# A change to a kernel

A Trainium2 kernel in Tile. Each change is traced through the code before it is run; then its result is given, and at the end why.

## The inputs

From the reference program:

~~~python
kernel_name = 'mk_conv_attn_hybrid_d2_conv_nhwc256_8cb289'
~~~

The reference program's inputs, by name, type and shape:

~~~text
x: float32 [8, 32, 32, 256]
L0_conv_conv_w: float32 [3, 3, 256, 192]
L0_conv_conv_b: float32 [192]
L0_conv_qkv_w: float32 [256, 192]
L0_conv_qkv_b: float32 [192]
L0_conv_attn_w: float32 [64, 64]
L0_conv_attn_b: float32 [64]
L0_conv_key_rel_w: float32 [63, 8]
L0_conv_key_rel_h: float32 [63, 8]
L1_attn_W_q: float32 [256, 128]
L1_attn_W_k: float32 [256, 128]
L1_attn_W_v: float32 [256, 128]
L1_attn_W_o: float32 [128, 256]
L1_attn_b_o: float32 [256]
L1_ffn_Wr: float32 [256, 8]
L1_ffn_br: float32 [8]
L1_ffn_W1: float32 [8, 256, 512]
L1_ffn_b1: float32 [8, 512]
L1_ffn_W2: float32 [8, 512, 256]
L1_ffn_b2: float32 [8, 256]
L1_ffn_gamma: float32 [256]
L1_ffn_beta: float32 [256]
~~~

## The kernel

This version passes the check below. Parts that the changes do not touch are left out, as marked.

~~~python
import math
from collections import deque
from contextlib import ExitStack
import concourse.bass as bass
import concourse.tile as tile
from concourse import mybir
from concourse._compat import with_exitstack
from concourse.masks import make_identity
FP = mybir.dt.float32
FR = mybir.dt.float32r
I32 = mybir.dt.int32
AF = mybir.ActivationFunctionType
ALU = mybir.AluOpType
AX = mybir.AxisListType
PSUM = bass.MemoryType.PSUM
P = 128
B, HH, WW, C = 8, 32, 32, 256
S = HH * WW
NT = S // P
KC = C // P
NH, DH, DK = 8, 8, 64
HG = 4
NG = NH // HG
CO = C - DK
U = 128
E, F = 8, 512
NF = F // P
TOPK = 2
IB = 256
R_M, R_Y = 32, 96
NIB = IB // P
GSIZE = 8
# ... lines 33 to 59 left out
):
# ... lines 61 to 63 left out
    const = ctx.enter_context(tc.tile_pool(name="const", bufs=1))
# ... lines 65 to 69 left out
    ident = const.tile([P, P], FP, tag="ident", name="ident")
# ... lines 71 to 82 left out
        nc.scalar.activation(y, y, AF.Exp, scale=-0.5)
# ... lines 84 to 87 left out
    def layer_stats(pool, st, mv, n, eps):
        for i in range(n):
            nc.vector.bn_aggr(mv[:, i, :], st[:, i : i + 1, :])
        rsqrt(pool, mv[:, 0:n, 1], eps)
    with ExitStack() as ph:
# ... lines 93 to 99 stand in the diff
        def load_image(b):
            t = work.tile([P, NT, C], FP, tag="T", name="T", bufs=2)
            for g in range(2):
                nc.sync.dma_start(
                    out=t[:, 4 * g : 4 * g + 4, :], in_=xt[b, g * 512 : g * 512 + 512].rearrange("(p k) c -> p k c", k=4)
                )
# ... lines 106 to 124 stand in the diff
        rawc = rawc.rearrange("p (a b n) -> p b a n", a=3, b=3)
        convw = wp.tile([P, 6, 3 * KC, CO], FP, tag="convw", name="convw")
        cw = convw.rearrange("p j (a k) o -> p j a (k o)", k=KC)
        nc.scalar.mul(cw[:, 0], rawc[:, 0], 0.25)
# ... lines 129 to 148 left out
        for kc in range(KC):
# ... lines 150 to 156 left out
        kqb = wp.tile([P, 1], FP, tag="kqb", name="kqb")
        nc.vector.tensor_copy(kqb, pkb[:, 0:1])
        kqs = wp.tile([P, 1], FP, tag="kqs", name="kqs")
# ... lines 160 to 168 left out
        wqkv1 = wp.tile([P, 3, KC, U], FP, tag="wqkv1", name="wqkv1")
# ... lines 170 to 177 left out
        gavg = wp.tile([P, P // GSIZE, GSIZE], FP, tag="gavg", name="gavg")
# ... lines 179 to 181 left out
        gavg = gavg.rearrange("p g d -> p (g d)")
# ... lines 183 to 188 left out
        rel = []
        M = 2 * HH - 1
        for n, table in (("h", key_rel_h), ("w", key_rel_w)):
# ... lines 192 to 198 left out
            tab = pt_tile(f"tab{n}")
            base, bd = tab[:, 0:M], tab[:, 512 : 512 + M * HG]
            nc.vector.tensor_copy(base, pt[:, 0:M])
            if n == "w":
# ... lines 203 to 205 left out
                base = steps
# ... lines 207 to 215 left out
        bhs, bws = rel
        KM = wp.tile([P, NH, S], FR, tag="KM", name="KM")
# ... lines 218 to 231 left out
        KMb = KM.bitcast(FP)
# ... lines 233 to 235 left out
        vkh = vk[:, :, 0 : NH * (DH + 1)].rearrange("p j (h d) -> p j h d", d=DH + 1)
        nc.gpsimd.memset(vkh[:, :, :, DH : DH + 1], 1.0)
        kds = [drw.tile([2, DK, S], FP, tag=f"kd{i}", name=f"kd{i}") for i in range(2)]
        fds = [[drw.tile([96 * HG, S], FP, tag=f"fd{i}{g}", name=f"fd{i}{g}") for g in range(NG)] for i in range(2)]
        fys = [[drw.tile([2, P, S], FP, tag=f"fy{i}{g}", name=f"fy{i}{g}") for g in range(NG)] for i in range(2)]
# ... lines 241 to 247 left out
        class Fill:
# ... lines 249 to 256 left out
            def send(self, us):
                self.step()
                self.left += us
                while self.dense and self.left > 0:
                    cost = next(self.dense[0], None)
                    if cost is None:
                        self.dense.popleft()
                    else:
                        self.left -= cost
                        self.owed -= cost
                self.left = min(self.left, 0.0)
            def add(self, work, cost):
                self.dense.append(work)
                self.owed += cost
            def finish(self):
                while self.chains or self.dense:
                    self.send(1e9)
# ... lines 274 to 302 stand in the diff
            nc.vector.tensor_tensor(dm, dm, var, ALU.add)
# ... lines 304 to 339 stand in the diff
            kd = kds[b % 2]
# ... lines 341 to 347 stand in the diff
                        pv[:, j, :],
                        lhsT=base[kc][:, j * P : (j + 1) * P],
                        rhs=qkvw[:, kc, 2 * DK : 3 * DK],
# ... lines 351 to 364 stand in the diff
                [base[kc].rearrange("p (y q k) -> p k y q", q=NQ, k=4)[:, r] for kc in range(KC)] for r in range(4)
            )
            def inner(j, kc, q=slice(0, NQ)):
                return V[j][:, kc, NQ : NQ + HH * NQ].rearrange("p (y q) -> p y q", q=NQ)[:, :, q]
            def dve(out, a, f, b, op=ALU.add):
                nc.vector.scalar_tensor_tensor(out, a, f, b, ALU.mult, op)
            def pool(out, a, b, op):
                nc.gpsimd.tensor_tensor(out, a, b, op)
# ... lines 373 to 402 stand in the diff
                for i in range(4):
                    nc.sync.dma_start(
                        out=qs.bitcast(FP)[32 * i : 32 * i + 32, g],
                        in_=kqb_[DK + 32 * g : DK + 32 * g + 32, i // 2, :],
                    )
            fd = fds[b % 2]
            for g in range(NG):
                for c in range(2):
                    nc.sync.dma_start(
                        out=fd[g].rearrange("(l c p) s -> c p l s", c=2, p=32)[c, :, 0:2],
                        in_=kqb_[DK + 32 * g : DK + 32 * g + 32],
                    )
            for g in range(NG):
                nc.gpsimd.tensor_copy(
# ... lines 417 to 437 stand in the diff
                        rhs=src[:, :, i * 32 : (i + 1) * 32],
# ... lines 439 to 471 stand in the diff
            for i, j in enumerate(pair):
                for dy in range(3):
                    for kc in range(KC):
# ... lines 475 to 487 left out
            else:
# ... lines 489 to 498 left out
                else:
                    for k in range(4):
                        nc.vector.scalar_tensor_tensor(
                            Tg[:, k], sd[k % 2], float(2**k), Tg[:, k], ALU.mult, ALU.add
                        )
            yield 0.36
        class Unit:
# ... lines 506 to 512 stand in the diff
                    nc.sync.dma_start(out=self.Fb[0 : R_M + 64, a], in_=fd[:, :, cols])
                for l in range(2):
                    r = R_Y + 16 * l
                    for a in range(2):
                        nc.sync.dma_start(
# ... lines 518 to 551 stand in the diff
                nc.vector.tensor_copy(mb, pm[0:8])
                for h in range(HG):
                    nc.sync.dma_start(
                        out=self.Fb[R_M : R_M + 33 : 32, :, h],
                        in_=mb.bitcast(FP)[h : 2 * HG : HG].unsqueeze(1).to_broadcast([2, 2, 512]),
                    )
            def weigh(self, j, hl):
                if j not in self.pts:
                    self.pts[j] = pt_tile("PT").rearrange("p (h s) -> p h s", h=HG)
                st = st_tile("st")
                nc.tensor.matmul(
                    st,
                    lhsT=KM[:, self.g * HG + hl, j * P : (j + 1) * P],
                    rhs=self.F[:, j // 4, hl, :],
                    start=True,
# ... lines 567 to 573 stand in the diff
                for hl in range(HG):
                    nc.tensor.matmul(
                        self.po[32 * hl : 32 * hl + 32, :],
                        lhsT=vk[:, j, (self.g * HG + hl) * (DH + 1) : (self.g * HG + hl) * (DH + 1) + 32],
                        rhs=pt[:, hl, :],
                        start=j == 0,
                        stop=j == NT - 1,
                    )
                if j == NT - 1:
# ... lines 583 to 589 stand in the diff
                        self.os[:, i : 512 : 4],
                        ident,
                    )
                pav = pa.rearrange("p (i h c) -> p i h c", i=4, h=HG)
                rc = work.tile([P, 4, HG, 1], FP, tag="rc", name="rc")
                nc.vector.reciprocal(rc, pav[:, :, :, DH : DH + 1])
                nc.vector.tensor_tensor(
                    at[:, self.half * 4 : self.half * 4 + 4, self.g * 32 : self.g * 32 + 32].rearrange(
                        "p i (h d) -> p i h d", d=DH
                    ),
                    pav[:, :, :, 0:DH],
                    rc.to_broadcast([P, 4, HG, DH]),
                    ALU.mult,
# ... lines 603 to 661 stand in the diff
                        pv[:, j, :],
                        lhsT=sec.nT[:, kc, t * P : (t + 1) * P],
                        rhs=wqkv1[:, 2, kc, :],
                        start=kc == 0,
                        stop=kc == KC - 1,
                    )
# ... lines 668 to 756 stand in the diff
                    self.turn()
            def turn(self):
                blk, i, pr = self.scored.pop(0)
                for c in range(2):
                    tp = st_tile("tp").rearrange("p (j t) -> p j t", j=4)
# ... lines 762 to 764 left out
                    dst = blk.pt[:, c * 4 : c * 4 + 4, i * P : (i + 1) * P]
# ... lines 766 to 773 left out
            def drain(self, ahead):
                while self.scored:
                    self.turn()
                    ahead(2)
                while self.turned:
                    self.turned.pop(0).finish()
# ... lines 780 to 830 stand in the diff
                            pa[:, i, :], lhsT=os[:, i * P : (i + 1) * P], rhs=wo, start=True, stop=True
                        )
                    for i in range(NIB):
# ... lines 834 to 837 left out
                for i in range(NIB):
                    it = ib * NIB + i
                    att.scores(blk, i, sec.qk[:, 0, it * P : (it + 1) * P], sec.qk[:, 1], blk.rs, 1.0 / math.sqrt(U))
# ... lines 841 to 847 stand in the diff
            layer_stats(work, sums.pop(b), mv2[:, b], NT, 1e-5)
            shift = work.tile([P, 2, NT], FP, tag="shift", name="shift")
            nc.vector.tensor_tensor(shift[:, 0, :], mv2[:, b, :, 0], mv2[:, b, :, 1], ALU.mult)
# ... lines 851 to 863 stand in the diff
            yield None
# ... lines 865 to 871 stand in the diff
                )
            nc.vector.tensor_copy(meanT[:, :, b], pmt[:, 0:KC])
            del T[b]
            yield None
        with tc.manual_schedule():
            nc.scalar.preload_act_table_set(LNEXP)
# ... lines 878 to 898 stand in the diff
    fw = ctx.enter_context(tc.tile_pool(name="fw", bufs=2))
    work = ctx.enter_context(tc.tile_pool(name="fwork", bufs=2))
    ps_t = ctx.enter_context(tc.tile_pool(name="ps_t", bufs=2, space=PSUM))
# ... lines 902 to 922 left out
        return small.tile(shape, FP, tag=name, name=name)
    plog = ps_t.tile([P, 512], FP, tag="t", name="plog")
    for kc in range(KC):
# ... lines 926 to 933 left out
        nc.scalar.activation(dst, d, AF.Exp, accum_out=s)
# ... lines 935 to 1007 left out
    def load_image(b):
        t = work.tile([P, NT, C], FP, tag="T2", name="T2")
        nc.sync.dma_start(out=t, in_=Td[b])
        return t
# ... lines 1012 to 1027 left out
    nxt = load_experts(0)
    tn = load_image(0)
    for b in range(B):
        ws, Tb = nxt, tn
        if b + 1 < B:
            tn = load_image(b + 1)
            nxt = load_experts(b + 1)
# ... lines 1035 to 1040 left out
        for kc in range(KC):
            for q in range(2):
                tp = ps_t.tile([P, 4, P], FP, tag="t", name="tp2")
                for j in range(4):
                    nc.tensor.transpose(tp[:, j, :], n2[:, q * 4 + j, kc * P : (kc + 1) * P], ident)
                dst = n2T[:, kc, q * 512 : (q + 1) * 512]
                src = tp.rearrange("p j t -> p (j t)")
# ... lines 1048 to 1052 left out
        for q in range(2):
# ... lines 1054 to 1069 left out
            st = work.tile([P, 4, 6], FP, tag="fst", name="fst")
            mv = work.tile([P, 4, 2], FP, tag="fmv", name="fmv")
# ... lines 1072 to 1124 left out
def kernel(**inputs):
# ... lines 1126 to 1132 left out
    for name in _INS:
        a = _np.ascontiguousarray(inputs[name])
        arrays[f"in_{name}_dram"] = a
        args.append(nc.dram_tensor(f"in_{name}_dram", a.shape, _mybir.dt.from_np(a.dtype), kind="ExternalInput").ap())
    for i, (shape, dtype) in enumerate(_OUTS):
        dt = _mybir.dt.from_np(_np.dtype(dtype))
        args.append(nc.dram_tensor(f"out_{i}_dram", shape, dt, kind="ExternalOutput").ap())
# ... lines 1140 to 1143 left out
~~~

## The check

Each version is built for the chip and then run in the instruction-level simulator with its race detector on. The run must end, and the outputs must be finite and agree with the reference within bounds. A version can fail by a data race, a semaphore race, a deadlock, NaN or inf, wrong values, a read of memory that it has not written, or a refusal by the build. The simulator fills memory that was never written with NaN and refuses most reads of bytes that still belong to an earlier tile. Tile gives a tile its slot at its first write; tiles of one tag take their slots in the order in which the code first writes them, while other ready work may be reordered; a deadlock over slots is found when the kernel is built.

## Change 1, to the kernel above

~~~diff
--- before.py
+++ after.py
@@ -93,7 +93,7 @@
         wp = ph.enter_context(tc.tile_pool(name="wp", bufs=1))
         work = ph.enter_context(tc.tile_pool(name="work", bufs=1))
         drw = ph.enter_context(tc.tile_pool(name="drw", bufs=1, space=bass.MemoryType.DRAM))
-        ps_lg = ph.enter_context(tc.tile_pool(name="ps_lg", bufs=2, space=PSUM))
+        ps_lg = ph.enter_context(tc.tile_pool(name="ps_lg", bufs=4, space=PSUM))
         ps_st = ph.enter_context(tc.tile_pool(name="ps_st", bufs=2, space=PSUM))
         ps_mi = ph.enter_context(tc.tile_pool(name="ps_mi", bufs=1, space=PSUM))
         ps_po = ph.enter_context(tc.tile_pool(name="ps_po", bufs=1, space=PSUM))
@@ -106,19 +106,21 @@
             return t
         T = {0: load_image(0)}
         def lg_tile(name):
-            return ps_lg.tile([P, 2, 512], FP, tag="lg", name=name)
+            return ps_lg.tile([P, 512], FP, tag="lg", name=name)
         def st_tile(name):
             return ps_st.tile([P, 512], FP, tag="st", name=name)
         def mi_tile(name):
             return ps_mi.tile([P, 512], FP, tag="mi", name=name)
         def pt_tile(name, dt=FP):
             return work.tile([P, 2048], dt, tag="pt", name=name, bufs=3)
-        def f_tile(name, dt=FR):
-            return work.tile([P, 2, HG, 512], dt, tag="F", name=name, bufs=3)
+        def f_tile(name, place, dt=FR):
+            return work.tile([P, 2, HG, 512], dt, tag=f"F{place}", name=name)
+        def b_tile(name, dt=FP):
+            return work.tile([P, S], dt, tag="b", name=name, bufs=3)
         qkvw = wp.tile([P, KC, 3 * DK], FP, tag="qkvw", name="qkvw")
         raww = pt_tile("raww")[:, 0 : KC * 3 * DK].rearrange("p (k o) -> p k o", k=KC)
         nc.scalar.dma_start(out=raww, in_=qkv_w.rearrange("(k p) o -> p k o", p=P))
-        rawc = f_tile("rawc", FP).rearrange("p a h s -> p (a h s)")[:, 0 : 9 * KC * CO]
+        rawc = f_tile("rawc", 2, FP).rearrange("p a h s -> p (a h s)")[:, 0 : 9 * KC * CO]
         nc.scalar.dma_start(
             out=rawc.rearrange("p (m o) -> p m o", o=CO), in_=conv_w.rearrange("a b (k p) o -> p (a b k) o", p=P)
         )
@@ -274,29 +276,24 @@
         fill = Fill()
         ready = {}
         def normalise(b):
-            st = work.tile([P, KC, 2, 6], FP, tag="gst", name="gst")
-            mv = work.tile([P, KC, 2], FP, tag="gmv", name="gmv")
-            def turned(kc):
+            st = work.tile([P, KC, 2, 6], FP, tag="lst", name="gst")
+            mv = work.tile([P, KC, 2], FP, tag="lmv", name="gmv")
+            def turned(kc, g):
                 tp = lg_tile("tpx")
-                for j in range(NT):
-                    nc.tensor.transpose(
-                        tp[:, j // 4, j % 4 : 512 : 4],
-                        T[b][:, j, kc * P : (kc + 1) * P],
-                        ident,
-                    )
+                for k in range(4):
+                    nc.tensor.transpose(tp[:, k:512:4], T[b][:, 4 * g + k, kc * P : (kc + 1) * P], ident)
                 return tp
             for kc in range(KC):
-                tp = turned(kc)
-                for q in range(2):
-                    nc.vector.bn_stats(st[:, kc, q, :], tp[:, q, :])
+                for g in range(2):
+                    nc.vector.bn_stats(st[:, kc, g, :], turned(kc, g))
+                    yield None
                 nc.vector.bn_aggr(mv[:, kc, :], st[:, kc].rearrange("p q s -> p (q s)"))
-                yield None
             mean, var = mv[:, :, 0:1], mv[:, :, 1:2]
             yield None
             pm = lg_tile("pm")
-            nc.tensor.matmul(pm[:, 0, 0:KC], lhsT=gavg, rhs=mv[:, :, 0], start=True, stop=True)
+            nc.tensor.matmul(pm[:, 0:KC], lhsT=gavg, rhs=mv[:, :, 0], start=True, stop=True)
             gm = work.tile([P, KC, 1], FP, tag="gm", name="gm")
-            nc.vector.tensor_copy(gm[:, :, 0], pm[:, 0, 0:KC])
+            nc.vector.tensor_copy(gm[:, :, 0], pm[:, 0:KC])
             dm = work.tile([P, KC, 1], FP, tag="dm", name="dm")
             nc.vector.tensor_tensor(dm, mean, gm, ALU.subtract)
             nc.vector.tensor_tensor(dm, dm, dm, ALU.mult)
@@ -304,36 +301,40 @@
             yield None
             yield None
             pv = lg_tile("pv")
-            nc.tensor.matmul(pv[:, 0, 0:KC], lhsT=gavg, rhs=dm[:, :, 0], start=True, stop=True)
+            nc.tensor.matmul(pv[:, 0:KC], lhsT=gavg, rhs=dm[:, :, 0], start=True, stop=True)
             gr = work.tile([P, KC], FP, tag="gr", name="gr")
-            nc.vector.tensor_copy(gr, pv[:, 0, 0:KC])
+            nc.vector.tensor_copy(gr, pv[:, 0:KC])
             rsqrt(work, gr, 1e-5)
-            base = [
-                work.tile([P, S], FP, tag="v1", name="base"),
-                work.tile([P, S], FP, tag="pr", name="base", bufs=2),
-            ]
-            for kc in range(KC):
-                tp = turned(kc)
-                nc.vector.tensor_scalar(
-                    base[kc], tp.rearrange("p a s -> p (a s)"), gm[:, kc, :], gr[:, kc : kc + 1], ALU.subtract, ALU.mult
-                )
-                yield None
+            for _ in range(3):
+                yield None
+            base = [b_tile("base") for kc in range(KC)]
+            for g in range(2):
+                for kc in range(KC):
+                    nc.vector.tensor_scalar(
+                        base[kc][:, g * 512 : g * 512 + 512],
+                        turned(kc, g),
+                        gm[:, kc, :],
+                        gr[:, kc : kc + 1],
+                        ALU.subtract,
+                        ALU.mult,
+                    )
+                    yield None
             nc.gpsimd.tensor_tensor(T[b], T[b], l0b.to_broadcast([P, NT, C]), ALU.add)
-            kq = work.tile([P, S], FP, tag="pr", name="kq", bufs=2)
+            kq = b_tile("kq")
             kqh = work.tile([P, 2, S], FR, tag="kqh", name="kqh")
             kqb_ = kqh.bitcast(FP)
-            pk = lg_tile("pk")
             for q in range(2):
+                pk = lg_tile("pk")
                 for kc in range(KC):
                     nc.tensor.matmul(
-                        pk[:, q, :],
+                        pk,
                         lhsT=qkvw[:, kc, 0 : 2 * DK],
                         rhs=base[kc][:, 512 * q : 512 * (q + 1)],
                         start=kc == 0,
                         stop=kc == KC - 1,
                     )
                 c = slice(q * 512, (q + 1) * 512)
-                nc.vector.tensor_scalar(kq[:, c], pk[:, q, :], kqb, kqs, ALU.add, ALU.mult)
+                nc.vector.tensor_scalar(kq[:, c], pk, kqb, kqs, ALU.add, ALU.mult)
                 nc.scalar.copy(kqh[:, 0, c], kq[:, c])
                 nc.gpsimd.tensor_tensor(kqh[:, 1, c], kq[:, c], kqh[:, 0, c], ALU.subtract)
                 yield None
@@ -341,7 +342,10 @@
             nc.sync.dma_start(out=kd.rearrange("l p s -> p l s"), in_=kqb_[0:DK])
             ready[b] = kqb_
             yield None
-            pv = lg_tile("pvv")[:, 0].rearrange("p (j c) -> p j c", c=DK)
+            while b > 0 and (done[b - 1] < NT or not may_query.get(b)):
+                yield None
+            qs, qx = queries(b)
+            pv = mi_tile("pvv").rearrange("p (j c) -> p j c", c=DK)
             for j in range(NT):
                 for kc in range(KC):
                     nc.tensor.matmul(
@@ -351,14 +355,19 @@
                         start=kc == 0,
                         stop=kc == KC - 1,
                     )
-                if j == 3:
+                if j % 2:
                     yield None
             v0[b] = work.tile([P, NT, DK], FP, tag="v0", name="v0")
             nc.vector.tensor_tensor(v0[b], pv, vb.unsqueeze(1).to_broadcast([P, NT, DK]), ALU.add)
             yield None
-            while b > 0 and done[b - 1] < NT:
-                yield None
             yield from combine(b, base)
+            yield from features(b, qs, qx)
+            yield None
+            yield None
+            yield None
+            units[b, 0] = Unit(b, 0)
+            yield None
+        may_query, units = {}, {}
         v0 = {}
         def combine(b, base):
             d0, d1, d2, d3 = (
@@ -373,30 +382,30 @@
             for kc in range(KC):
                 dve(inner(5, kc), d1[kc], -4.0, d3[kc])
                 dve(inner(0, kc), d0[kc], -4.0, d2[kc])
-            for kc in range(KC):
                 pool(inner(1, kc), inner(5, kc), inner(0, kc), ALU.add)
                 pool(inner(2, kc), inner(5, kc), inner(0, kc), ALU.subtract)
-            for kc in range(KC):
                 pool(inner(0, kc), d3[kc], d1[kc], ALU.subtract)
                 pool(inner(5, kc), d2[kc], d0[kc], ALU.subtract)
+                yield None
             done[b] = 0
             fill.add(convolve_pair(b, 0, (1, 2)), 12 * 0.36)
             yield None
+            yield None
             h, t = slice(1, NQ), slice(0, NQ - 1)
             for kc in range(KC):
-                yield None
                 dve(inner(3, kc), inner(5, kc), 2.0, inner(0, kc))
                 dve(inner(4, kc), inner(5, kc), -2.0, inner(0, kc))
+                yield None
                 dve(inner(5, kc), inner(5, kc), -4.0, d2[kc], ALU.subtract)
                 dve(inner(0, kc), d1[kc], -4.0, inner(0, kc))
                 dve(inner(0, kc, h), d3[kc][:, :, t], 4.0, inner(0, kc, h))
                 pool(inner(5, kc, t), inner(5, kc, t), d0[kc][:, :, h], ALU.add)
+                yield None
             for g, pair in ((0, (3, 4)), (0, (0, 5)), (1, (1, 2)), (1, (3, 4)), (1, (0, 5))):
                 fill.add(convolve_pair(b, g, pair), 12 * 0.36)
-            yield None
         def queries(b):
             kqb_ = ready.pop(b)
-            scr = f_tile("scr").rearrange("p w h s -> p (w h s)")
+            scr = f_tile("scr", b % 2).rearrange("p w h s -> p (w h s)")
             qs = scr[:, 0 : 2 * S].rearrange("p (g s) -> p g s", g=NG)
             qx = scr[:, 2 * S : 4 * S].rearrange("p (g s) -> p g s", g=NG)
             for g in range(NG):
@@ -417,21 +426,18 @@
                     qx[:, g].rearrange("p (x y) -> p y x", y=HH), qs[:, g].rearrange("p (y x) -> p y x", x=WW)
                 )
             return qs, qx
-        def keys(b):
+        def keys(b, g):
+            hs = slice(g * HG, (g + 1) * HG)
             for i in range(4):
                 nc.sync.dma_start(
-                    out=KMb[8 * i : 8 * i + 8], in_=kds[b % 2][i % 2].rearrange("(d h) s -> d h s", h=NH)
+                    out=KMb[8 * i : 8 * i + 8, hs],
+                    in_=kds[b % 2][i % 2].rearrange("(d h) s -> d h s", h=NH)[:, hs],
                 )
         def features(b, qs, qx):
-            turned = [
-                work.tile([P, 2, S], FR, tag="kqh", name="rel"),
-                pt_tile("rel", FR).rearrange("p (l s) -> p l s", l=2),
-            ]
-            for which, half in ((1, 0), (1, 1), (0, 0), (0, 1)):
-                pr = lg_tile("prel").rearrange("p a (i g s) -> p (a i) g s", g=NG, s=32)
-                tab, src = ((bhs, qs), (bws, qx))[which]
-                for n in range(16):
-                    i = half * 16 + n
+            def piece(tab, src, q):
+                pr = lg_tile("prel").rearrange("p (i g s) -> p i g s", g=NG, s=32)
+                for n in range(8):
+                    i = q * 8 + n
                     nc.tensor.matmul(
                         pr[:, n],
                         lhsT=tab[:, (WW - 1 - i) * HG : (2 * WW - 1 - i) * HG],
@@ -439,33 +445,39 @@
                         start=True,
                         stop=True,
                     )
-                    if n == 7:
-                        yield None
-                if which == 0:
-                    rows = pt_tile("rel", FR).rearrange("p (g l s) -> p g l s", g=NG, l=2)
+                return pr
+            for q in range(4):
+                pr = piece(bhs, qs, q).rearrange("p i g s -> p g i s")
+                r = b_tile("rel", FR).rearrange("p (l g s) -> p l g s", l=2, g=NG)
+                hi, lo = (r[:, l].rearrange("p g (i s) -> p g i s", s=32) for l in range(2))
+                nc.scalar.copy(hi, pr)
+                nc.vector.tensor_tensor(lo, pr, hi, ALU.subtract)
                 for g in range(NG):
-                    if which == 0:
-                        ps = pr[:, :, g, :]
-                        hi, lo = (rows[:, g, l].rearrange("p (y x) -> p y x", x=WW) for l in range(2))
-                    else:
-                        ps = pr[:, :, g, :].rearrange("p x y -> p y x")
-                        hi, lo = (
-                            turned[g][:, l].rearrange("p (y x) -> p y x", x=WW)[:, :, half * 16 : half * 16 + 16]
-                            for l in range(2)
-                        )
+                    nc.sync.dma_start(
+                        out=fys[b % 2][g][:, :, q * 256 : q * 256 + 256].rearrange("l p s -> p l s"),
+                        in_=r.bitcast(FP)[:, :, g],
+                    )
+                yield None
+            whole = work.tile([P, 2, S], FR, tag="kqh", name="rel")
+            turned = [[whole[:, l] for l in range(2)], [b_tile("rel", FR) for l in range(2)]]
+            for q in range(4):
+                pr = piece(bws, qx, q)
+                for g in range(NG):
+                    ps = pr[:, :, g].rearrange("p x y -> p y x")
+                    hi, lo = (t.rearrange("p (y x) -> p y x", x=WW)[:, :, q * 8 : q * 8 + 8] for t in turned[g])
                     nc.scalar.copy(hi, ps)
                     nc.vector.tensor_tensor(lo, ps, hi, ALU.subtract)
-                    if which == 0:
-                        nc.sync.dma_start(
-                            out=fys[b % 2][g][:, :, half * 512 : half * 512 + 512].rearrange("l p s -> p l s"),
-                            in_=rows.bitcast(FP)[:, g],
-                        )
-                    elif half == 1:
-                        tb = turned[g].bitcast(FP)
-                        dst = fds[b % 2][g][R_M * HG : (R_M + 64) * HG].rearrange("(l p) s -> p l s", p=P)
-                        for p in (slice(HG, 64), slice(64, P)):
-                            nc.sync.dma_start(out=dst[p], in_=tb[p])
-                yield None
+                if q < 3:
+                    yield None
+            for g in range(NG):
+                dst = fds[b % 2][g][R_M * HG : (R_M + 64) * HG].rearrange("(l p) s -> p l s", p=P)
+                for p in (slice(HG, 64), slice(64, P)):
+                    if g == 0:
+                        nc.sync.dma_start(out=dst[p], in_=whole.bitcast(FP)[p])
+                    else:
+                        for l in range(2):
+                            nc.sync.dma_start(out=dst[p, l], in_=turned[g][l].bitcast(FP)[p])
+            yield None
         done = {}
         def convolve_pair(b, g, pair):
             pc = mi_tile("pc")[:, 0 : 2 * CO].rearrange("p (j o) -> p j o", j=2)
@@ -506,7 +518,7 @@
             def __init__(self, b, n):
                 self.half, self.g = divmod(n, NG)
                 g, cols = self.g, slice(self.half * 512, self.half * 512 + 512)
-                self.F = f_tile("F")
+                self.F = f_tile("F", 2 if n == 3 else (b + n) % 2)
                 self.Fb = self.F.bitcast(FP)
                 fd = fds[b % 2][g].rearrange("(r h) s -> r h s", h=HG)
                 for a in range(2):
@@ -518,34 +530,37 @@
                             out=self.Fb[r : r + 16, a],
                             in_=fys[b % 2][g][l, 64 * a : 64 * a + 64, cols].rearrange("(i h) s -> i h s", h=HG),
                         )
-                self.mx = work.tile([P, 4, HG], FP, tag="mx", name="mx", bufs=2)
-                self.scored = 0
+                self.mx = work.tile([P, 2, 4, HG], FP, tag="mx", name="mx", bufs=2)
+                self.scored = self.gathered = 0
                 self.pts = {}
                 self.po = None
             def score(self):
-                i, hl = divmod(self.scored, HG)
+                n, a = divmod(self.scored, 2)
+                i, hl = divmod(n, HG)
                 self.scored += 1
                 lg = lg_tile("lg")
-                for a in range(2):
-                    nc.tensor.matmul(
-                        lg[:, a, :],
-                        lhsT=self.F[:, a, hl, i * P : (i + 1) * P],
-                        rhs=KM[:, self.g * HG + hl, a * 512 : (a + 1) * 512],
-                        start=True,
-                        stop=True,
-                    )
-                nc.vector.tensor_reduce(
-                    self.mx[:, i, hl : hl + 1], lg.rearrange("p a s -> p (a s)"), AX.X, ALU.max, negate=True
+                nc.tensor.matmul(
+                    lg,
+                    lhsT=self.F[:, a, hl, i * P : (i + 1) * P],
+                    rhs=KM[:, self.g * HG + hl, a * 512 : (a + 1) * 512],
+                    start=True,
+                    stop=True,
                 )
+                nc.vector.tensor_reduce(self.mx[:, a, i, hl : hl + 1], lg, AX.X, ALU.max, negate=True)
             def fold(self):
+                assert self.scored == 32
+                m = self.mx[:, 0]
+                nc.vector.tensor_tensor(m, m, self.mx[:, 1], ALU.min)
                 mh = work.tile([P, 4, 2, HG], FR, tag="mh", name="mh", bufs=2)
-                nc.vector.tensor_copy(mh[:, :, 0, :], self.mx)
-                nc.vector.tensor_tensor(mh[:, :, 1, :], self.mx, mh[:, :, 0, :], ALU.subtract)
-                pm = lg_tile("pmx")[:, 0, :]
+                nc.vector.tensor_copy(mh[:, :, 0, :], m)
+                nc.vector.tensor_tensor(mh[:, :, 1, :], m, mh[:, :, 0, :], ALU.subtract)
+                self.mh = mh
+            def fold_in(self):
+                pm = lg_tile("pmx")
                 for i in range(4):
                     nc.tensor.transpose(
                         pm[0:8, i * P : (i + 1) * P],
-                        mh.bitcast(FP)[:, i].rearrange("p l h -> p (l h)"),
+                        self.mh.bitcast(FP)[:, i].rearrange("p l h -> p (l h)"),
                         ident,
                     )
                 mb = work.tile([8, 512], FR, tag="aT", name="mb")
@@ -567,7 +582,8 @@
                     stop=True,
                 )
                 nc.scalar.activation(self.pts[j][:, hl, :], st, AF.Exp)
-            def gather(self, j):
+            def gather(self):
+                j, self.gathered = self.gathered, self.gathered + 1
                 if self.po is None:
                     self.po = ps_po.tile([P, 512], FP, tag="po", name="po")
                 pt = self.pts.pop(j)
@@ -583,7 +599,7 @@
                     self.os = work.tile([P, 512], FP, tag="os", name="os")
                     nc.scalar.copy(self.os, self.po)
             def settle(self, at):
-                pa = lg_tile("pa")[:, 0, :]
+                pa = lg_tile("pa")
                 for i in range(4):
                     nc.tensor.transpose(
                         pa[:, i * P : (i + 1) * P],
@@ -603,59 +619,64 @@
                 )
         class Second:
             def __init__(self, b):
-                big = f_tile("nqk", FP).rearrange("p w h s -> p (w h s)")
+                big = f_tile("nqk", 2, FP).rearrange("p w h s -> p (w h s)")
                 self.nT = big[:, 0 : 2 * S].rearrange("p (k s) -> p k s", k=KC)
                 self.qk = big[:, 2 * S : 4 * S].rearrange("p (i s) -> p i s", i=2)
-                self.v = work.tile([P, NT, U], FP, tag="v1", name="v1")
-        def project(b, at, sec, half, gaps):
+                self.v = b_tile("v1").rearrange("p (t u) -> p t u", u=U)
+        def project(b, sec, half, gaps):
             ts = range(half * 4, half * 4 + 4)
             cols = slice(half * 512, (half + 1) * 512)
+            at = ats[b]
             tp = lg_tile("tpa")
             for j, t in enumerate(ts):
-                nc.tensor.transpose(tp[0:DK, 0, j * P : (j + 1) * P], at[:, t, :], ident)
+                nc.tensor.transpose(tp[0:DK, j * P : (j + 1) * P], at[:, t, :], ident)
             aT = work.tile([DK, 512], FP, tag="aT", name="aT")
-            nc.vector.tensor_copy(aT, tp[0:DK, 0, :])
+            nc.vector.tensor_copy(aT, tp[0:DK])
             for _ in range(gaps[0]):
                 yield None
-            assert done[b] >= half * 4 + 4
-            pp = lg_tile("pp")[:, 0, 0 : 4 * DK].rearrange("p (t c) -> p t c", c=DK)
+            assert done[b] == NT
+            pp = lg_tile("pp")[:, 0 : 4 * DK].rearrange("p (t c) -> p t c", c=DK)
             for j in range(4):
                 nc.tensor.matmul(pp[:, j, :], lhsT=aT[:, j * P : (j + 1) * P], rhs=aw, start=True, stop=True)
             Th = T[b][:, half * 4 : half * 4 + 4]
             nc.vector.tensor_tensor(Th[:, :, CO:C], pp, Th[:, :, CO:C], ALU.add)
             st = work.tile([P, 4, 6], FP, tag="lst", name="lst")
             mv = work.tile([P, 4, 2], FP, tag="lmv", name="lmv")
+            yield None
             for j in range(4):
                 nc.vector.bn_stats(st[:, j, :], Th[:, j, :])
+                if j % 2:
+                    yield None
             layer_stats(work, st, mv, 4, 1e-5)
             for _ in range(gaps[1]):
                 yield None
-            tps = lg_tile("tpn")
+            tps = [lg_tile("tpn") for kc in range(KC)]
             for j in range(4):
                 n = work.tile([P, 2 * CO], FP, tag="n", name="n", bufs=2)[:, 0:C]
                 nc.vector.tensor_scalar(n, Th[:, j, :], mv[:, j, 0:1], mv[:, j, 1:2], ALU.subtract, ALU.mult)
                 for kc in range(KC):
-                    nc.tensor.transpose(tps[:, kc, j * P : (j + 1) * P], n[:, kc * P : (kc + 1) * P], ident)
+                    nc.tensor.transpose(tps[kc][:, j * P : (j + 1) * P], n[:, kc * P : (kc + 1) * P], ident)
                 nc.gpsimd.tensor_tensor(Th[:, j, :], Th[:, j, :], n, ALU.add)
             for kc in range(KC):
                 if kc == 0:
-                    nc.vector.tensor_copy(sec.nT[:, kc, cols], tps[:, kc, :])
+                    nc.vector.tensor_copy(sec.nT[:, kc, cols], tps[kc])
                 else:
-                    nc.scalar.copy(sec.nT[:, kc, cols], tps[:, kc, :])
+                    nc.scalar.copy(sec.nT[:, kc, cols], tps[kc])
             nc.gpsimd.tensor_tensor(Th, Th, bo.to_broadcast([P, 4, C]), ALU.add)
             for _ in range(gaps[2]):
                 yield None
-            pq = lg_tile("pq")
             for i in range(2):
+                pq = lg_tile("pq")
                 for kc in range(KC):
                     nc.tensor.matmul(
-                        pq[:, i, :], lhsT=wqkv1[:, i, kc, :], rhs=sec.nT[:, kc, cols], start=kc == 0, stop=kc == KC - 1
+                        pq, lhsT=wqkv1[:, i, kc, :], rhs=sec.nT[:, kc, cols], start=kc == 0, stop=kc == KC - 1
                     )
                 if i == 0:
-                    nc.vector.tensor_copy(sec.qk[:, i, cols], pq[:, i, :])
+                    nc.vector.tensor_copy(sec.qk[:, i, cols], pq)
                 else:
-                    nc.scalar.copy(sec.qk[:, i, cols], pq[:, i, :])
-            pv = lg_tile("pv1")[:, 0, :].rearrange("p (j u) -> p j u", u=U)
+                    nc.scalar.copy(sec.qk[:, i, cols], pq)
+                yield None
+            pv = lg_tile("pv1").rearrange("p (j u) -> p j u", u=U)
             for j, t in enumerate(ts):
                 for kc in range(KC):
                     nc.tensor.matmul(
@@ -668,89 +689,104 @@
             nc.scalar.copy(sec.v[:, half * 4 : half * 4 + 4, :], pv)
             yield None
         NU = 2 * NG
-        LAG = 2
-        def first_layer(b, units):
-            at = work.tile([P, NT, DK], FP, tag="at", name="at")
-            if b > 0:
-                fill.chains.append(token_mean(b - 1))
-            sec = None
+        def take_values(b):
+            nc.gpsimd.tensor_copy(vkh[:, :, :, 0:DH], v0.pop(b).rearrange("p j (h d) -> p j h d", d=DH))
+        def fetch(b):
+            T[b] = load_image(b)
+            for _ in range(4):
+                yield None
+        def pace(b, s, p):
+            if done.get(b, NT) < NT:
+                left, later = 4 * (15 - s) - p, 5.0 if s < NT else 0.0
+            else:
+                left, later = 4 * (32 - s + 15) - p, 5.0
+            return max(fill.owed - later, 0.0) / max(left, 1)
+        ats = {}
+        def settle(b, n):
+            if n == 0:
+                ats[b] = work.tile([P, NT, DK], FP, tag="at", name="at")
+            units[b, n].settle(ats[b])
+        def first_layer(b):
             more = b + 1 < B
-            lead = NT + LAG
-            for s in range(units[0].scored // 2, NU * NT + lead + 1):
-                u, j = divmod(s, NT)
-                w, k = divmod(s - lead, NT)
-                g, l = divmod(s - lead - 1, NT)
-                score, weigh = u < NU, 0 <= w < NU
-                if s % NT == 0 and 0 < u <= NU:
-                    units[u - 1].fold()
-                    if u < NU - 1:
-                        units.append(Unit(b, u + 1))
-                if s == 12 and more:
-                    T[b + 1] = load_image(b + 1)
-                    fill.chains.append(normalise(b + 1))
-                if s == 3 * NT + 4:
-                    sec = Second(b)
-                    fill.chains.append(project(b, at, sec, 0, (2, 4, 2)))
-                if s == 4 * NT + 3 and more:
-                    while b + 1 not in ready:
-                        fill.send(0.4)
-                    qs = queries(b + 1)
-                us = 0.13
-                if done[b] < NT:
-                    us = fill.owed / (2 * max(17 - s, 1))
-                if score:
-                    units[u].score()
-                if weigh:
-                    units[w].weigh(k, 0)
-                if not score:
-                    fill.send(0.2)
-                if score:
-                    units[u].score()
-                if weigh:
-                    units[w].weigh(k, 1)
-                if score:
-                    fill.send(us)
-                if 0 <= g < NU:
-                    units[g].gather(l)
-                if weigh:
-                    units[w].weigh(k, 2)
-                if g > 0 and l == 0:
-                    units[g - 1].settle(at)
-                fill.send(us if score else 0.2)
-                if weigh:
-                    units[w].weigh(k, 3)
-            while fill.chains:
-                fill.send(0.4)
-            assert done[b] == NT
-            rel = None
-            if more:
-                keys(b + 1)
-                rel = features(b + 1, *qs)
-            fill.send(0.7)
-            if more:
-                next(rel)
-            units[NU - 1].settle(at)
-            fill.send(0.7)
-            for c in project(b, at, sec, 1, (1, 6, 1)):
-                if c is None:
-                    fill.send(0.6)
-            if more:
-                next(rel)
-            return sec, rel
+            for s in range(NU * NT):
+                n, j = divmod(s, NT)
+                unit = units[b, n]
+                nxt = (b, n + 1) if n + 1 < NU else (b + 1, 0) if more else None
+                if s == 0:
+                    if b > 0:
+                        keys(b, 1)
+                elif s == NT:
+                    units[b, 2] = Unit(b, 2)
+                    if b > 0:
+                        while fill.chains:
+                            fill.send(0.4)
+                        second_layer(b - 1, sec, units[b, 0].gather, units[b, 2])
+                        fill.chains.append(token_mean(b - 1))
+                    else:
+                        units[b, 0].gather()
+                    if more:
+                        fill.chains.append(fetch(b + 1))
+                        fill.chains.append(normalise(b + 1))
+                elif s == NT + 1:
+                    units[b, 3] = Unit(b, 3)
+                elif s == 2 * NT:
+                    may_query[b + 1] = True
+                elif s == 3 * NT and more:
+                    keys(b + 1, 0)
+                    units[b + 1, 1] = Unit(b + 1, 1)
+                for p in range(HG):
+                    place = 4 * j + p
+                    unit.weigh(j, p)
+                    if nxt in units:
+                        u = units[nxt]
+                        while u.scored < min(32, (place - 3) * 4 // 3 + 1):
+                            u.score()
+                        if place == 28:
+                            u.fold()
+                        elif place == 30:
+                            u.fold_in()
+                    elif nxt is not None:
+                        assert place < 28
+                    if p == 1:
+                        if j > 0:
+                            unit.gather()
+                        elif n > 1:
+                            units[b, n - 1].gather()
+                        elif s == 0 and b > 0:
+                            units[b - 1, NU - 1].gather()
+                    if place == 3:
+                        if n > 0:
+                            settle(b, n - 1)
+                        elif b > 0:
+                            settle(b - 1, NU - 1)
+                    if s == 0 and p == 2:
+                        take_values(b)
+                    if s == 1 and p == 0 and b > 0:
+                        sec = Second(b - 1)
+                        for half in range(2):
+                            fill.chains.append(project(b - 1, sec, half, (2, 4, 2)))
+                    fill.send(pace(b, s, p) * (0.6 if p == 1 else 1.13))
         class Attention:
             def __init__(self):
                 self.scored, self.turned = [], []
                 self.beside = lambda: None
             def scores(self, blk, i, q, k, rs, scale):
-                lg = lg_tile("lg1")
+                lg = [lg_tile("lg1") for h in range(2)]
+                nm = work.tile([P, 3], FP, tag="nm", name="nm", bufs=4)
                 for h in range(2):
-                    nc.tensor.matmul(lg[:, h, :], lhsT=q, rhs=k[:, h * 512 : (h + 1) * 512], start=True, stop=True)
-                lg = lg.rearrange("p h k -> p (h k)")
-                nm = work.tile([P, 1], FP, tag="nm", name="nm", bufs=4)
-                nc.vector.tensor_reduce(nm, lg, AX.X, ALU.max, negate=True)
-                nc.vector.tensor_scalar(nm, nm, scale, None, ALU.mult)
-                pr = work.tile([P, S], FP, tag="pr", name="pr", bufs=2)
-                nc.scalar.activation(pr, lg, AF.Exp, bias=nm, scale=scale, accum_out=rs[:, i : i + 1])
+                    nc.tensor.matmul(lg[h], lhsT=q, rhs=k[:, h * 512 : (h + 1) * 512], start=True, stop=True)
+                    nc.vector.tensor_reduce(nm[:, h : h + 1], lg[h], AX.X, ALU.max, negate=True)
+                nc.vector.tensor_scalar(nm[:, 2:3], nm[:, 0:1], nm[:, 1:2], scale, ALU.min, ALU.mult)
+                pr = b_tile("pr")
+                for h in range(2):
+                    nc.scalar.activation(
+                        pr[:, h * 512 : (h + 1) * 512],
+                        lg[h],
+                        AF.Exp,
+                        bias=nm[:, 2:3],
+                        scale=scale,
+                        accum_out=rs[:, h, i : i + 1],
+                    )
                 self.scored.append((blk, i, pr))
                 self.beside()
                 if len(self.scored) > 1:
@@ -780,51 +816,36 @@
         class Block:
             def __init__(self, finish):
                 self.pt = pt_tile("pt").rearrange("p (j q) -> p j q", j=NT)
-                self.rs = work.tile([P, NIB], FP, tag="rs", name="rs", bufs=4)
+                self.rs = work.tile([P, 2, NIB], FP, tag="rs", name="rs", bufs=4)
                 self._finish = finish
             def finish(self):
                 rc = work.tile([P, NIB], FP, tag="rc1", name="rc1", bufs=2)
-                nc.vector.reciprocal(rc, self.rs)
+                nc.vector.tensor_tensor(rc, self.rs[:, 0], self.rs[:, 1], ALU.add)
+                nc.vector.reciprocal(rc, rc)
                 self._finish(self.pt, rc)
         att = Attention()
-        def take_values(b):
-            nc.gpsimd.tensor_copy(
-                vkh[:, :, :, 0:DH], v0.pop(b).rearrange("p j (h d) -> p j h d", d=DH)
-            )
-        def second_layer(b, sec, rel):
-            more = b + 1 < B
+        def second_layer(b, sec, before, unit):
             st2 = work.tile([P, NT, 6], FP, tag="lst2", name="lst2")
-            units = []
-            if more:
-                take_values(b + 1)
-            pieces = [2]
+            hooks = [before]
             def beside():
-                if more and pieces[0] < 8:
-                    next(rel)
-                    pieces[0] += 1
-                    if pieces[0] in (6, 8):
-                        units.append(Unit(b + 1, pieces[0] // 2 - 3))
-                    fill.send(0.35)
-                else:
-                    ahead(2)
+                if hooks:
+                    hooks.pop()()
+                fill.send(0.35)
             def ahead(n):
-                for _ in range(n if units else 0):
-                    units[0].score()
+                for _ in range(n if unit else 0):
+                    unit.score()
                 fill.send(0.35)
             att.beside = beside
             for ib in range(S // IB):
                 def finish(pt, rc, ib=ib):
-                    po = ps_po.tile([P, 512], FP, tag="po", name="po1")
+                    po = lg_tile("po1")
                     for jc in range(NT):
                         nc.tensor.matmul(
                             po[:, 0:IB], lhsT=sec.v[:, jc, :], rhs=pt[:, jc, :], start=jc == 0, stop=jc == NT - 1
                         )
                     os = work.tile([P, 512], FP, tag="os", name="os1")[:, 0:IB]
                     nc.scalar.copy(os, po[:, 0:IB])
-                    if ib >= 2:
-                        ahead(2)
-                    else:
-                        fill.send(0.5)
+                    ahead(2 if ib >= 2 else 0)
                     pa = st_tile("pa1").rearrange("p (i c) -> p i c", c=C)
                     for i in range(NIB):
                         nc.tensor.matmul(
@@ -841,7 +862,6 @@
             ahead(2)
             att.drain(ahead)
             sums[b] = st2
-            return units
         sums = {}
         def token_mean(b):
             nc.sync.dma_start(out=Td[b], in_=T[b])
@@ -851,13 +871,11 @@
             nc.vector.tensor_reduce(shift[:, 1, 0:1], shift[:, 0, :], AX.X, ALU.add)
             for _ in range(3):
                 yield None
-            pm = lg_tile("pmean")[:, 0, :]
+            pm = lg_tile("pmean")
             for t in range(NT):
                 nc.tensor.matmul(
                     pm[0:1, 0:C], lhsT=mv2[:, b, t, 1:2], rhs=T[b][:, t, :], start=t == 0, stop=t == NT - 1
                 )
-                if t == 3:
-                    yield None
             nc.tensor.matmul(pm[0:1, C : C + 1], lhsT=shift[:, 1, 0:1], rhs=inv_s, start=True, stop=True)
             off = work.tile([1, 1], FP, tag="off", name="off")
             nc.scalar.copy(off, pm[0:1, C : C + 1])
@@ -865,7 +883,7 @@
             mrow = work.tile([1, 2 * CO], FP, tag="n", name="mrow", bufs=2)[:, 0:C]
             nc.vector.tensor_scalar(mrow, pm[0:1, 0:C], 1.0 / S, off, ALU.mult, ALU.subtract)
             yield None
-            pmt = lg_tile("pmt")[:, 0, :]
+            pmt = lg_tile("pmt")
             for kc in range(KC):
                 nc.tensor.matmul(
                     pmt[:, kc : kc + 1], lhsT=mrow[:, kc * P : (kc + 1) * P], rhs=one, start=True, stop=True
@@ -878,21 +896,26 @@
             fill.chains.append(normalise(0))
             while fill.chains:
                 fill.send(1.0)
-            rel = features(0, *queries(0))
-            keys(0)
-            while 0 not in v0:
+            units[0, 1] = Unit(0, 1)
+            for g in range(NG):
+                keys(0, g)
+            for _ in range(32):
+                units[0, 0].score()
+                fill.send(0.2)
+            units[0, 0].fold()
+            fill.send(0.4)
+            units[0, 0].fold_in()
+            fill.send(2.0)
+            for b in range(B):
+                first_layer(b)
+            units[B - 1, NU - 1].gather()
+            settle(B - 1, NU - 1)
+            sec = Second(B - 1)
+            for half in range(2):
+                fill.chains.append(project(B - 1, sec, half, (1, 3, 1)))
+            while fill.chains:
                 fill.send(1.0)
-            take_values(0)
-            units = []
-            for i in range(8):
-                fill.send(1.5)
-                next(rel)
-            for g in range(NG):
-                units.append(Unit(0, g))
-            fill.send(5.0)
-            for b in range(B):
-                sec, rel = first_layer(b, units)
-                units = second_layer(b, sec, rel)
+            second_layer(B - 1, sec, lambda: None, None)
             fill.chains.append(token_mean(B - 1))
             fill.finish()
     small = ctx.enter_context(tc.tile_pool(name="small", bufs=1))
~~~

### Trace

1. Hunks in order.
   - `ps_lg`: bufs 2 to 4, tile `[P,2,512]` to `[P,512]`.
   - `f_tile`: gains a place, so one tag with three slots becomes tags F0, F1, F2 with one slot each. New `b_tile`, tag "b", three slots, replaces "v1" and "pr".
   - `normalise`: half-width pieces; `gst`/`gmv` share tags lst/lmv; a wait on `done` and `may_query`; `pvv` moves to the mi bank; queries, features and `Unit(b, 0)` join the chain.
   - `combine`: yields moved. `keys`: per group g. `features`: eight pieces.
   - `Unit`: `mx` doubled, `fold` split into `fold`/`fold_in`, `gather` counts for itself.
   - `Second`, `project`: nqk in F2, v1 in "b".
   - `first_layer`: rewritten; `second_layer(b - 1, ...)` is now called inside image b at `s == NT`.
   - `Attention`, `Block`: halves with two maxima and two sums.
   - `second_layer`: `po1` moves to tag "lg"; a `before` hook is added.
   - Prologue and epilogue rewritten.

2. PSUM banks. A `[P,512]` fp32 tile is 2 KiB, one bank. 4 + 2 + 1 + 1 = 8 banks; earlier 2×2 + 2 + 1 + 1 = 8. The Trainium skill's PSUM page gives 8 banks per partition, so this fits exactly.

3. SBUF growth. F: three slots of 16 KiB before and after. "b": 3×4 KiB against v1 4 KiB plus pr 8 KiB, equal. `mx` grows by 64 bytes per slot; `nm` and `rs` by a few bytes. Small.

4. F places. Can `scr(b+1)` need a slot whose owner is read later? It takes F[(b+1)%2], held by Unit(b,1), whose last `weigh` is at s=15. `may_query[b + 1] = True` is set at s=16, so the chain writes it after that. Unit(b+1,1) at s=24 takes F[b%2] from Unit(b,2), last weighed at s=23. Unit(b,2) at s=8 takes the slot of Unit(b,0), last weighed at s=7. Unit(b,3) at s=9 takes F2 after `second_layer` has used nqk at s=8. Closed by `if n == 3 else (b + n) % 2`.

5. KM. `keys(b + 1, 0)` at s=24 overwrites heads of g=0, last read by Unit(b,2) at s=23. `keys(b, 1)` at s=0 overwrites g=1 after Unit(b-1,3) finished at s=31. Scores of (b+1,0) begin at s=24, below the `keys` call. Orders agree.

6. Scoring counts. At place 28 the bound is `min(32, 25*4//3+1)` = min(32, 34) = 32, so `assert self.scored == 32` holds. For n=3, units (b+1,0) must exist by place 27. After s=16 the chain has about 4+1 yields for values, 8 for combine, 8 for features and 3 more, 24 in all, against 32 sends before s=24. How `step` advances chains is in left-out lines; at one yield per send the unit is in time.

7. Gathers and values. In image b, `unit.gather()` at p=1 for j=1..7 makes seven gathers of unit 0 (indices 0..6). The eighth, index 7, happens at s=8: directly for b=0, through `units[b, 0].gather` passed as `before` for b>0. `take_values(b)` at s=0, p=2 follows the last gather of (b-1,3) at p=1. The po bank is passed on in order: each unit's last gather precedes the next unit's first.

8. What does index 7 do? `if j == NT - 1:` allocates `self.os = work.tile([P, 512], FP, tag="os", name="os")` and writes it with `nc.scalar.copy(self.os, self.po)`. The pool is `tile_pool(name="work", bufs=1)` and no bufs argument is given, so "os" has one slot. Its reader is `settle`, which transposes `self.os[:, i : 512 : 4]`.

9. Who else uses "os"? `finish` in `second_layer`: `os = work.tile([P, 512], FP, tag="os", name="os1")[:, 0:IB]`, same pool, same one slot. Question: can os1 be written while a unit's os is still unread?
   Take b=1, s=8. `unit` is units[1,1]. `second_layer(0, sec, units[1, 0].gather, units[1, 2])` runs first. The first `att.scores` calls `self.beside()`, which pops the hook: gather index 7 of unit (1,0), writing os. Later `finish` for ib=0 writes os1 by `nc.scalar.copy(os, po[:, 0:IB])`. The settling of (1,0) comes only from `if place == 3: if n > 0: settle(b, n - 1)`, at s=8, p=3, after `second_layer` has returned. No printed line inside `second_layer` settles it.

10. Consequence. os1's first write needs the slot of unit (1,0)'s os, released only after settle's transposes. In code order these transposes stand behind the `pa1` matmuls, which read os1. So the ACT copy waits for a TensorE instruction that stands behind one waiting for the ACT copy. The code is under `tc.manual_schedule()`.
    Could reordering pull settle forward? Its target is `pa = lg_tile("pa")`, tag "lg", with four slots and first writes in code order. Before it stand `po1` for ib=0..3, each released only by its copy into os1. The first four would hold all four slots, and their copies are blocked; `pa` would need a fifth. The cycle stays under any permitted order.
    In the old code `units[NU - 1].settle(at)` ran before `second_layer`, so no unit's os was live across it.

11. Remaining places, briefly. "b" in `second_layer`: v1 holds one slot and pr two, with at most two scored entries; `normalise(b+1)` is appended after that call. "pt": PT of index 7 is popped by the hook before any block's pt is written in `turn`, within three slots. `pvv` shares mi with `pc`, but `done[b - 1] < NT` keeps convolutions of the previous image out, and those of image b are added later. New operands: PSUM reads are by VectorE, ScalarE; gpsimd lines touch SBUF only.

12. Weighing. Slots F, KM, pt and b hand over in order. The one-slot "os" tag does not: unit (1,0)'s os is live across the whole of `second_layer(0, ...)`, which needs that slot four times. The cycle is certain for b=1 and is met when slots are assigned, before any values are computed. The forecast is a deadlock, most likely reported by the build.

Verdict before the run: it deadlocks (chance of passing: 4 in 100).

### Result

The version deadlocked.

~~~text
DeadlockException: Deadlock detected!
Tile os1_2706 (needed by I-2707, InstTensorCopy from kernel.py::847) is waiting for a slot of tag 'os' of pool 'work' (bufs=1); all of that tag's slots are held by os_2611.
If the tiles on a line above must be live at the same time, raise bufs= for their tag or give some of them another tag.
  line 1163, in kernel: with _tile.TileContext(nc) as tc:
~~~

## Trying a fix

Steps 8 to 10 found this fault: os1_2706, written by the copy I-2707, wants the one 'os' slot, held by os_2611, unit (1,0)'s os. The repair can read that os before the first `finish`; settling in the hook needs no further SBUF, unlike another slot.

~~~diff
--- before.py
+++ after.py
@@ -718,11 +718,14 @@
                 elif s == NT:
                     units[b, 2] = Unit(b, 2)
+                    def before():
+                        units[b, 0].gather()
+                        settle(b, 0)
                     if b > 0:
                         while fill.chains:
                             fill.send(0.4)
-                        second_layer(b - 1, sec, units[b, 0].gather, units[b, 2])
+                        second_layer(b - 1, sec, before, units[b, 2])
                         fill.chains.append(token_mean(b - 1))
                     else:
-                        units[b, 0].gather()
+                        before()
                     if more:
                         fill.chains.append(fetch(b + 1))
@@ -756,7 +759,7 @@
                             units[b - 1, NU - 1].gather()
                     if place == 3:
-                        if n > 0:
+                        if n > 1:
                             settle(b, n - 1)
-                        elif b > 0:
+                        elif n == 0 and b > 0:
                             settle(b - 1, NU - 1)
                     if s == 0 and p == 2:
~~~

The transposes of `settle` now precede every `po1` and os1, so "os" is free for all four blocks. The hook runs after both `lg1` halves were read, so `pa` finds an "lg" slot. The "at" slot is free too, since the projections of image b-1 ended before `second_layer`. Each unit is still settled once, and no tile is added. What remains is a fault that the deadlock hid, perhaps a race or the SBUF total. Chance of passing: 79 in 100.

The patched version passed the check.

The run confirms the forecast: the cycle over "os" is gone, and no hidden fault showed; the patched version was not run on a chip. The patch cures the fault for the check and keeps the change. It no longer places weighing and fill work between unit 0's last gather and its settle, also for image 0, where no second layer stands between them. A separate tag for `os1` would be another repair, untried here, only if SBUF had room for its slot.

## Why change 1 failed

The rule, from the message and the code: the last reader of a one-slot tag's holder must be issued before the next tile's first write, unless it can be moved ahead of it.

On a chip. The build stops while the instructions are being ordered, so no program exists and nothing reaches a chip.

The trace in hindsight. The trace's forecast was right, and steps 8 to 10 decided it.

The recount agrees: `S // IB` gives 4 copies into `os1`; seven gathers fall at j=1..7 and the eighth in the hook; 4 + 1 + 8 + 8 + 3 = 24 yields stand against 32 sends. Step 6 rested on the left-out body of `step`, as it said. The argument in step 10 that four `po1` tiles fill the "lg" slots was not needed for the message, which names tag 'os', and that state is not reached. The first `pa1` reads os1 and is written before the `tp` tiles of the last block in tag "st", so the last `po1` is never written. The conclusion stands, since `pa` comes after that `po1` in the order of tag "lg".

The first build stopped at the deadlock, so the F, KM and pt orders of steps 4, 5 and 11 were first run in the patched version. It passed with those lines unchanged.

To carry over. When a change moves one phase inside another, list the tags both phases write and count their slots. Where the inner phase needs a slot that an outer tile holds, check that the tile's last reader is issued before that first write, or can be moved ahead of it.
